# Sinkhorn scaling, GRU-conditioned experts, attention and a routed mixture-of-experts layer

A Trainium2 kernel in raw Bass, and a series of changes to it. Each change is traced through the code, then its result is given.

The kernel runs as a row of functions, each with its own buffers and blocks in which the engines work as separate instruction streams ordered by explicit semaphores. `sinkhorn` scales an exponentiated matrix, `plan_ffn_gru` applies the plan and runs a 32-step recurrence beside a feed-forward network, and `attention` walks 16 chunks of 8 batches with a softmax that subtracts its maximum. `project_and_route` adds the projection, scores 8 experts and gives every one of the 4096 tokens a row of `sorted_x`: a running `carry` plus a rank made by matmuls against `before` and `every`. The pool engine prepares the constants as a chain of steps on `made`, each step waiting for its own increment, and then scatters the rows by `slot_i` while the sync engine fills row ranges with `nobody`. `experts` loads 39 tiles of 128 rows at the addresses in `base_i`, applies the selected expert and scatters the rows to `out`.

## The inputs

The reference program's inputs, by name, type and shape:

~~~text
x: float32 [128, 32, 128]
fside_BxS_0: float32 [128, 32]
cond_1024: float32 [128, 128]
L0_ffn_gate_weight: float32 [8, 128]
L0_ffn_gate_bias: float32 [8]
L0_ffn_up_weights: float32 [8, 64, 128]
L0_ffn_down_weights: float32 [8, 128, 64]
L0_ffn_shared_up_weight: float32 [256, 128]
L0_ffn_shared_down_weight: float32 [128, 256]
L1_cond_Wz: float32 [256, 128]
L1_cond_bz: float32 [128]
L1_cond_Wr: float32 [256, 128]
L1_cond_br: float32 [128]
L1_cond_Wh: float32 [256, 128]
L1_cond_bh: float32 [128]
L1_cond_Wp: float32 [128, 128]
L1_cond_bp: float32 [128]
L1_ffn_ln1_w: float32 [128]
L1_ffn_ln1_b: float32 [128]
L1_ffn_w_qkv: float32 [128, 384]
L1_ffn_w_proj: float32 [128, 128]
L1_ffn_ln2_w: float32 [128]
L1_ffn_ln2_b: float32 [128]
L1_ffn_gate_w: float32 [128, 8]
L1_ffn_gate_b: float32 [8]
L1_ffn_w1: float32 [8, 128, 512]
L1_ffn_w2: float32 [8, 512, 128]
~~~

## The kernel

This version passes the check below. Parts that the changes do not touch are left out, as marked.

~~~python
import concourse.bass as bass
from concourse import mybir
from contextlib import ExitStack
F32 = mybir.dt.float32
BF16 = mybir.dt.bfloat16
I32 = mybir.dt.int32
ALU = mybir.AluOpType
ACT = mybir.ActivationFunctionType
AX = mybir.AxisListType
P = 128
B, N, D = 128, 32, 128
T = B * N
G = T // P
BG = P // N
MU, TOL, EPS, ITERS = 0.1, 1e-9, 1e-12, 31
class Memory:
    def __init__(self, nc, ctx):
        self.nc, self.ctx = nc, ctx
    def sb(self, name, shape, dt=F32):
        return self.ctx.enter_context(self.nc.sbuf_tensor(name, shape, dt))
    def ps(self, name, shape, dt=F32):
        return self.ctx.enter_context(self.nc.psum_tensor(name, shape, dt))
    def sem(self, name):
        return self.ctx.enter_context(self.nc.semaphore(name))
# ... lines 25 to 27 left out
    def step(self, ins):
        ins.then_inc(self.sem, 1)
        self.n = self.n + 1
        self.eng.wait_ge(self.sem, self.n)
# ... lines 32 to 35 left out
HALVES = 2
HG = G // HALVES
HBT = B // HALVES
TJ = 4
def sinkhorn(nc, io, consts, K, KT, u_last, v_last, early, x_n):
    ident, ones = consts.ident, consts.ones
    LOADS = 4
    GL, BL, W = G // LOADS, B // LOADS, T // LOADS
    TI = HG // TJ
    WIDE = 32
    with ExitStack() as ctx:
# ... lines 47 to 94 left out
        with nc.Block() as block:
            @block.sync
            def _(sp):
                sp.dma_start(r_t[:], io["r_t"]).then_inc(s["cr_in"], 16)
                sp.dma_start(c_t[:], io["cond_t"]).then_inc(s["cr_in"], 16)
                for c in range(LOADS):
                    sp.dma_start(Kv[:, c * GL:(c + 1) * GL, :], xv[:, c * GL:(c + 1) * GL, :]).then_inc(x_in[c], 16)
                for c in range(LOADS):
                    sp.dma_start(KT[:, c * W:(c + 1) * W], io["x_t"][:, c * W:(c + 1) * W]).then_inc(xt_in[c], 16)
                sp.wait_ge(u_mm[1], 2)
                sp.dma_start(early.wx[:], io["gru_wx"].rearrange("(g p) d -> p g d", p=P)).then_inc(early.gru_in, 16)
                sp.dma_start(early.wh[:], io["gru_wh"].rearrange("(g p) d -> p g d", p=P)).then_inc(early.gru_in, 16)
                sp.dma_start(early.wp[:], io["gru_wp"]).then_inc(early.gru_in, 16)
                sp.dma_start(early.bias[:], io["gru_b"]).then_inc(early.gru_in, 16)
                sp.dma_start(early.h_in[:], io["cond_t"]).then_inc(early.gru_in, 16)
                sp.dma_start(early.up[:], io["up0_t"]).then_inc(early.ffn_in, 16)
                sp.dma_start(early.down[:], io["down0_t"].rearrange("(j p) d -> p j d", p=P)).then_inc(early.ffn_in, 16)
                sp.dma_start(x_n[:], io["x_nt"]).then_inc(early.ffn_in, 16)
                sp.dma_start(early.gate_w[:], io["gate_w0_t"]).then_inc(early.gate_in, 16)
                sp.dma_start(early.gate_b[:], io["gate_b0"].broadcast_to([P, 8])).then_inc(early.gate_in, 16)
            @block.gpsimd
            def _(pool):
# ... lines 117 to 150 left out
            def _(act):
                fn = nc.scalar.activation
                for c in range(LOADS):
                    act.wait_ge(x_in[c], 16)
                    fn(K[:, c * W:(c + 1) * W], K[:, c * W:(c + 1) * W], ACT.Exp, scale=-1.0 / MU).then_inc(s["k_exp"], 1)
                for c in range(LOADS):
                    act.wait_ge(xt_in[c], 16)
                    fn(KT[:, c * W:(c + 1) * W], KT[:, c * W:(c + 1) * W], ACT.Exp, scale=-1.0 / MU).then_inc(s["kt_exp"], 1)
                act.wait_ge(s["made"], 15)
                for h in range(HALVES):
                    act.sem_inc(v_kept[h], 1)
                with nc.scalar.Fori(0, ITERS) as i:
                    act.wait_ge(s["diffed"], i + 1)
                    fn(over[:, 0, :], u_diff[:], ACT.Abs).then_inc(s["u_read"], 1)
                    act.wait_ge(s["u_read"], i + 2)
                    fn(over[:, 1, :], over[:, 0, :], ACT.Relu, bias=neg_tol[:],
                       accum_out=moved[:, bass.ds(i, 1)]).then_inc(s["judged"], 1)
                    act.wait_ge(s["judged"], i + 1)
                    for h in range(HALVES):
                        act.wait_ge(v_ready[h], i + 1)
                        nc.scalar.copy(v_hist[:, i + 1, h * HBT:(h + 1) * HBT], v_cur[:, h, :]).then_inc(v_kept[h], 1)
            @block.tensor
            def _(pe):
                mm = nc.tensor.matmul
                pe.wait_ge(s["made"], 15)
                pe.wait_ge(s["ksums"], LOADS)
                mm(ps_s[:, 0:G], same_batch[:], ksum[:], start=True, stop=True).then_inc(s["sums_mm"], 1)
# ... lines 178 to 209 left out
            def _(dve):
# ... lines 211 to 214 left out
                for n in range(LOADS):
                    dve.wait_ge(s["k_exp"], n + 1)
                    v.tensor_reduce(ksum[:, n * GL:(n + 1) * GL], Kv[:, n * GL:(n + 1) * GL, :], AX.X, ALU.add).then_inc(s["ksums"], 1)
                dve.wait_ge(s["made"], 15)
                dve.wait_ge(s["cr_in"], 32)
                dve.wait_ge(s["clear"], 1)
# ... lines 221 to 224 left out
                for h in range(HALVES):
                    gs = slice(h * HG, (h + 1) * HG)
                    tt(diagonal(h), first_u[:, gs].rearrange("p (j i) -> p j i", i=TI)[:, :, :, None].broadcast_to([P, TJ, TI, BG]),
                       own_batch[:, None, None, :].broadcast_to([P, TJ, TI, BG]), ALU.mult).then_inc(u_ready[h], 1)
                v.tensor_scalar(least[:], own_sum[:], EPS, None, ALU.mult).then_inc(s["dve"], 1)
                tt(r_sum[:], r_t[:], own_sum[:], ALU.mult).then_inc(s["dve"], 1)
                tt(r_blk[:], r_t[:, :, None].broadcast_to([P, G, BG]),
                   own_batch[:, None, :].broadcast_to([P, G, BG]), ALU.mult).then_inc(s["dve"], 1)
                c.n = c.n + 3
                v.tensor_copy(u_hist[:, 1, :], r_t[:]).then_inc(u_kept[0], 1)
                dve.wait_ge(s["dve"], c.n)
                dve.sem_inc(u_kept[1], 1)
                def scale_by_c(n):
                    dve.wait_ge(s["kt_exp"], n + 1)
                    here = KTv[:, n * BL:(n + 1) * BL, :]
                    tt(here, here, c_t[:, n * BL:(n + 1) * BL, None].broadcast_to([P, BL, N]), ALU.mult).then_inc(s["kt_scaled"], 1)
                def clamp(h, i):
                    dve.wait_ge(v_mm[h], i + 1)
# ... lines 243 to 275 left out
        with nc.Block() as block:
            @block.tensor
            def _(pe):
                nc.tensor.matmul(ps_s[0:1, 0:ITERS], ones[:, 0:1], moved[:], start=True, stop=True).then_inc(s["overs"], 1)
            @block.vector
            def _(dve):
                v = nc.vector
                c = Chain(dve, s["kdone"])
                dve.wait_ge(s["overs"], 1)
                c.step(v.tensor_scalar(still[:, 0, :], ps_s[0:1, 0:ITERS], 0.0, float(2 * ITERS), ALU.is_gt, ALU.mult))
                c.step(v.tensor_tensor(still[:, 1, :], still[:, 0, :], rounds[:], ALU.add))
                c.step(v.tensor_reduce(stop[:], still[:, 1, :], AX.X, ALU.min))
                c.step(v.tensor_scalar(stop_i[:], stop[:], float(ITERS), None, ALU.min))
                k = v.value_load(stop_i[0:1, 0:1], min_val=0, max_val=ITERS)
                c.step(v.tensor_tensor(u_last[:], u_hist[:, k + 1, :], kinv[:], ALU.mult))
                c.step(v.tensor_tensor(v_last[:], v_hist[:, k, :], c_t[:], ALU.mult))
# ... lines 292 to 307 left out
class LateWeights:
    COUNT = 6
# ... lines 310 to 317 left out
class Schedule:
    J, JR, STEPS = 6, 4, 4
    ORDER = (4, 5, 0, 1, 2, 3)
    QS = N // STEPS
    PAIRS = QS * J
    UPS_FIRST = 12
    DOWNS_FIRST = 8
    ACT_CAP = 3
    RELUS = 3
# ... lines 327 to 360 left out
def plan_ffn_gru(nc, io, consts, K, KT, u_last, v_last, pt_n, x_n, x1, ys, early, late, w1, w2, w_ready):
    ident = consts.ident
    E, GE = 8, 4
    CH = 4
    W = 512
    CB = CH * BG
    Z, R, C = range(3)
    S = Schedule()
    J, JR, STEPS, QS, PAIRS, ORDER = S.J, S.JR, S.STEPS, S.QS, S.PAIRS, S.ORDER
    SLOTS_H = S.UPS_FIRST + 2
    wx, wh, wp, bias, h_in, up, down = early.wx, early.wh, early.wp, early.bias, early.h_in, early.up, early.down
    gate_w, gate_b, prefer = early.gate_w, early.gate_b, early.prefer
    cw_d = nc.dram_tensor("cw_d", (E, T), F32, kind="Internal").ap()
    with ExitStack() as ctx:
# ... lines 375 to 416 left out
        with nc.Block() as block:
            @block.sync
            def _(sp):
# ... lines 420 to 441 left out
                sp.dma_start(late.gate_w[:], io["gate_w1"]).then_inc(late.loaded, 16)
                sp.dma_start(late.gate_b[:], io["gate_b1"].broadcast_to([P, 8])).then_inc(late.loaded, 16)
                sp.dma_start(late.ln1_wb[:], io["ln1_wb"]).then_inc(late.loaded, 16)
                sp.dma_start(late.ln2_wb[:], io["ln2_wb"]).then_inc(late.loaded, 16)
# ... lines 446 to 539 left out
            def _(act):
                fn = nc.scalar.activation
                def rectify(p):
                    act.wait_ge(h_mm, p + 1)
                    if p >= S.RELUS:
                        before = p - S.RELUS
                        if before in S.squares:
                            act.wait_ge(squared, S.squares[before])
                        else:
                            act.wait_ge(gated, S.gates[before])
                    fn(relu[:, p % S.RELUS, :], ps_h[p % 2][:], ACT.Relu).then_inc(relu_done, 1)
                def square(p):
                    act.wait_ge(relu_done, S.relus[p])
                    if p >= SLOTS_H:
                        act.wait_ge(y_mm, p - SLOTS_H + 1)
                    fn(act2[:, p % SLOTS_H, :], relu[:, p % S.RELUS, :], ACT.Square).then_inc(squared, 1)
                def ffn(ops):
                    for what, p in ops:
# ... lines 558 to 565 left out
                act.wait_ge(l_mm, G // CH)
                fn(scores[:], ps_l, ACT.Sigmoid).then_inc(scored, 1)
                for p in range(S.UPS_FIRST):
                    rectify(p)
# ... lines 570 to 575 left out
                for t in range(N):
                    q, k = divmod(t, STEPS)
                    act.wait_ge(gates_mm, t * 2 + 1)
                    fn(gate[:, R, :], ps_r[:, 0:B], ACT.Sigmoid, bias=bias[:, R:R + 1]).then_inc(r_done, 1)
                    act.wait_ge(gates_mm, t * 2 + 2)
                    fn(gate[:, Z, :], ps_z[:, 0:B], ACT.Sigmoid, bias=bias[:, Z:Z + 1]).then_inc(z_done, 1)
                    act.wait_ge(c_mm, t + 1)
                    fn(gate[:, C, :], ps_c[t % 2][:, 0:B], ACT.Tanh, bias=bias[:, C:C + 1]).then_inc(c_done, 1)
                    ops = S.act_at[t]
                    if k == STEPS - 1 and q < QS - 1:
                        ffn(ops[:1])
                        act.wait_ge(p_mm, q + 1)
                        fn(h_in[:], ps_p[:, 0:B], ACT.Tanh, bias=bias[:, 3:4]).then_inc(h_done, 1)
                        ffn(ops[1:])
                    else:
                        ffn(ops)
            @block.vector
            def _(dve):
                v = nc.vector
                tt = v.tensor_tensor
                def gating(p):
                    q, k = divmod(p, J)
                    here = act2[:, p % SLOTS_H, :]
                    if S.shared[p]:
# ... lines 600 to 602 left out
                        r = relu[:, p % S.RELUS, :]
                        tt(here, r, r, ALU.mult).then_inc(gated, 1)
                    else:
                        dve.wait_ge(squared, S.squares[p])
                        dve.wait_ge(w_back[q % 2], 32 * (q // 2) + 32)
                        tt(here, here, cw_b[:, q % 2, ORDER[k], :], ALU.mult).then_inc(gated, 1)
                def add(q):
                    dve.wait_ge(y_mm, (q + 1) * J)
# ... lines 611 to 613 left out
                for c in range(G // CH + 1):
                    if c < G // CH:
                        tt(Kv[:, c * CH:(c + 1) * CH, :], Kv[:, c * CH:(c + 1) * CH, :],
                           u_last[:, c * CH:(c + 1) * CH, None].broadcast_to([P, CH, D]), ALU.mult).then_inc(scaled, 1)
                    if c >= 1:
                        b = c - 1
                        dve.wait_ge(t_mm, b + 1)
                        tt(KT[:, b * W:(b + 1) * W].rearrange("p (b n) -> p b n", n=N),
                           ps_t[b % 2][:].rearrange("p (b n) -> p b n", n=N),
                           v_last[:, b * CB:(b + 1) * CB, None].broadcast_to([P, CB, N]), ALU.mult).then_inc(pt_ready, 1)
                c = Chain(dve, dve_s)
                dve.wait_ge(early.pref, 1)
# ... lines 626 to 715 left out
LN_EPS = 1e-5
TC = 4
CHUNKS = N // TC
# ... lines 719 to 731 left out
            def _(pe):
                for c in range(CHUNKS):
                    if c >= 2:
                        pe.wait_ge(y_out, c - 1)
                    for k in range(TC):
                        last = nc.tensor.transpose(ps_n[c % 2][:, k * D:(k + 1) * D], ys[:, c * TC + k, :], ident[:])
                    last.then_inc(y_mm, 1)
                for c in range(CHUNKS):
                    if c < 2:
                        pe.wait_ge(y_out, CHUNKS - 1 + c)
                    else:
                        pe.wait_ge(r_out, c - 1)
                    for k in range(TC):
                        last = nc.tensor.transpose(ps_n[c % 2][:, k * D:(k + 1) * D], x1[:, c * TC + k, :], ident[:])
                    last.then_inc(r_mm, 1)
                for c in range(CHUNKS):
                    pe.wait_ge(xh_done, (c + 1) * TC)
                    if c >= 2:
                        pe.wait_ge(x_out, c - 1)
                    for k in range(TC):
                        last = nc.tensor.transpose(ps_x[c % 2][:, k * B:(k + 1) * B], xh[:, c * TC + k, :], ident[:])
                    last.then_inc(x_mm, 1)
            @block.scalar
            def _(act):
                with nc.scalar.Fori(0, CHUNKS // 2) as q:
                    for k in range(2):
                        act.wait_ge(y_mm, q * 2 + k + 1)
                        nc.scalar.copy(y_nat[:, bass.ds((q * 2 + k) * TC, TC), :],
                                       ps_n[k][:].rearrange("p (t d) -> p t d", d=D)).then_inc(y_out, 1)
                def residual(c):
                    act.wait_ge(r_mm, c + 1)
                    nc.scalar.copy(rows[:, c * TC:(c + 1) * TC, RESID:RESID + D],
                                   ps_n[c % 2][:].rearrange("p (t d) -> p t d", d=D)).then_inc(r_out, 1)
                for c in range(3):
                    residual(c)
                act.wait_ge(stats, 1)
                nc.scalar.activation(st.root[:], st.var[:], ACT.Sqrt).then_inc(rooted, 1)
                for c in range(3, CHUNKS):
                    residual(c)
                act.wait_ge(late.loaded, 16 * late.COUNT)
                with nc.scalar.Fori(0, CHUNKS // 2) as q:
                    for k in range(2):
                        act.wait_ge(x_mm, q * 2 + k + 1)
                        nc.scalar.activation(xn_t[:, :, bass.ds((q * 2 + k) * TC, TC)].rearrange("p b t -> p t b"),
                                             ps_x[k][:].rearrange("p (t b) -> p t b", b=B),
                                             ACT.Identity, scale=wb[:, 0:1], bias=wb[:, 1:2]).then_inc(x_out, 1)
            @block.vector
            def _(dve):
                v = nc.vector
                with nc.vector.Fori(0, CHUNKS) as q:
                    dve.wait_ge(y_out, q + 1)
                    for k in range(TC):
                        last = v.bn_stats(st.six[:, q * TC + k, :], y_nat[:, q * TC + k, :])
                    last.then_inc(own, 1)
                c = Chain(dve, own, CHUNKS)
                dve.wait_ge(own, CHUNKS)
                st.variance(v, c)
                dve.sem_inc(stats, 1)
                dve.wait_ge(rooted, 1)
                st.inverse_root(v, c)
                for t in range(N):
                    v.tensor_scalar(xh[:, t, :], y_nat[:, t, :], st.mean[:, t:t + 1], st.rstd[:, t:t + 1],
                                    ALU.subtract, ALU.mult).then_inc(xh_done, 1)
def attention(nc, io, consts, xn_t, o_t, late):
    ident = consts.ident
    CB = 8
    NC = B // CB
    GR = CB // BG
    J, R, DK = 4, 4, 8
    CT = CB * N
    SCALE = 1.0 / float(DK) ** 0.5
    with ExitStack() as ctx:
        mem = Memory(nc, ctx)
        w_qkv = late.w_qkv
        block_mask = mem.sb("block_mask", [P, J, R])
        head_mask = mem.sb("head_mask", [P, J])
        warm = mem.sb("warm", [P, 1])
        qs = mem.sb("qs", [P, CB, N])
        km = mem.sb("km", [P, CB, J, N])
        vb = mem.sb("vb", [P, 2, CB, J, R, DK])
        most = mem.sb("most", [P, R, GR * J])
        total = mem.sb("total", [P, 2, GR * J * R])
        prob = mem.sb("prob", [P, 2, GR * J, R, N])
        prob_t = mem.sb("prob_t", [P, GR, J, P])
        ps_qk = mem.ps("ps_qk", [P, 2, CT])
        ps_v = mem.ps("ps_vv", [P, 512])
        ps_s = mem.ps("ps_ss", [P, R, 512])
        ps_t = mem.ps("ps_pt", [P, J * P])
        ps_o = mem.ps("ps_o", [P, J * P])
        names = ("masks", "qkv_mm", "s_mm", "t_mm", "o_mm", "qk_out", "v_out", "t_out", "o_out", "max_done",
                 "sub_done", "exp_done", "sum_done", "inv_done", "norm_done", "vb_clear", "begun")
        (masks, qkv_mm, s_mm, t_mm, o_mm, qk_out, v_out, t_out, o_out, max_done, sub_done, exp_done, sum_done,
         inv_done, norm_done, vb_clear, begun) = (mem.sem("t_" + n) for n in names)
        scores_view = ps_s[:, :, 0:CT].rearrange("p r (a k) -> p r a k", k=N)
        with nc.Block() as block:
            @block.gpsimd
            def _(pool):
                g = nc.gpsimd
                g.memset(vb[:], 0.0).then_inc(vb_clear, 1)
                c = Chain(pool, masks)
                c.step(g.memset(block_mask[:], 1.0))
                c.step(g.affine_select(out=block_mask[:], in_=block_mask[:], compare_op=ALU.is_ge, fill=0.0, base=0,
                                       pattern=[[-DK, J], [-J * DK, R]], channel_multiplier=1))
                c.step(g.affine_select(out=block_mask[:], in_=block_mask[:], compare_op=ALU.is_ge, fill=0.0,
                                       base=DK - 1, pattern=[[DK, J], [J * DK, R]], channel_multiplier=-1))
                with nc.gpsimd.Fori(0, NC // 2) as i:
                    for k in range(2):
                        pool.wait_ge(inv_done, i * 2 + k + 1)
                        e = prob[:, k].rearrange("p a r n -> p (a r) n")
                        g.tensor_tensor(e, e, total[:, k, :, None].broadcast_to([P, GR * J * R, N]),
                                        ALU.mult).then_inc(norm_done, 1)
            @block.tensor
            def _(pe):
# ... lines 845 to 870 left out
                def mix(c, k):
# ... lines 872 to 879 left out
                    last.then_inc(o_mm, 1)
                def body(c, k, before, after):
                    scores(c)
                    if before:
                        turn(c - 1, 1 - k)
                    if after:
                        pe.wait_ge(v_out, c + 1)
                        project(c + 1)
                    if before:
                        mix(c - 1, 1 - k)
                pe.wait_ge(late.loaded, 16 * late.COUNT)
                project(0)
                body(0, 0, False, True)
                body(1, 1, True, True)
                with nc.tensor.Fori(1, NC // 2 - 1) as i:
                    body(i * 2, 0, True, True)
                    body(i * 2 + 1, 1, True, True)
                body(NC - 2, 0, True, True)
                body(NC - 1, 1, True, False)
                turn(NC - 1, 1)
                mix(NC - 1, 1)
            @block.scalar
            def _(act):
                fn = nc.scalar.activation
                act.wait_ge(masks, 4)
                fn(warm[:], head_mask[:, 0:1], ACT.Exp)
                act.sem_inc(o_out, 1)
                act.sem_inc(t_out, 2)
                def heads_apart(c):
                    act.wait_ge(qkv_mm, c + 1)
                    nc.scalar.copy(qs[:].rearrange("p b n -> p (b n)"), ps_qk[:, 0, :])
                    for j in range(J):
                        last = fn(km[:, :, j, :], ps_qk[:, 1, :].rearrange("p (b n) -> p b n", n=N), ACT.Copy,
                                  scale=head_mask[:, j:j + 1])
                    last.then_inc(qk_out, 1)
                def turned(c):
                    for g, bank in enumerate((ps_t, ps_o)):
                        act.wait_ge(t_mm, c * GR + g + 1)
                        nc.scalar.copy(prob_t[:, g].rearrange("p j n -> p (j n)"), bank[:]).then_inc(t_out, 1)
                def output(c):
                    act.wait_ge(o_mm, c + 1)
                    nc.scalar.copy(o_t[:, :, bass.ds(c * CB, CB)].rearrange("p n b -> p b n"),
                                   ps_o[:, 0:CT].rearrange("p (b n) -> p b n", n=N)).then_inc(o_out, 1)
                def body(c, k, before, after):
                    act.wait_ge(sub_done, c + 2)
                    e = prob[:, k].rearrange("p a r n -> p (a r n)")
                    fn(e, e, ACT.Exp, scale=SCALE).then_inc(exp_done, 1)
                    if before:
                        turned(c - 1)
                    if after:
                        heads_apart(c + 1)
                    if before:
                        output(c - 1)
                heads_apart(0)
                body(0, 0, False, True)
                body(1, 1, True, True)
                with nc.scalar.Fori(1, NC // 2 - 1) as i:
                    body(i * 2, 0, True, True)
                    body(i * 2 + 1, 1, True, True)
                body(NC - 2, 0, True, True)
                body(NC - 1, 1, True, False)
                turned(NC - 1)
                output(NC - 1)
            @block.vector
            def _(dve):
                v = nc.vector
                dve.wait_ge(masks, 3)
                v.tensor_reduce(head_mask[:], block_mask[:], AX.X, ALU.add).then_inc(masks, 1)
                dve.sem_inc(sub_done, 1)
                dve.wait_ge(vb_clear, 1)
                def place_v(c, k):
# ... lines 951 to 955 left out
                    last.then_inc(v_out, 1)
                def body(c, k, before, after):
                    dve.wait_ge(s_mm, c + 1)
                    v.tensor_reduce(most[:], scores_view, AX.X, ALU.max).then_inc(max_done, 1)
# ... lines 960 to 962 left out
                    v.tensor_tensor(prob[:, k].rearrange("p a r n -> p r a n"), scores_view,
                                    most[:, :, :, None].broadcast_to([P, R, GR * J, N]), ALU.subtract).then_inc(sub_done, 1)
                    dve.wait_ge(exp_done, c + 1)
                    v.tensor_reduce(total[:, k], prob[:, k].rearrange("p a r n -> p (a r) n"), AX.X,
# ... lines 967 to 983 left out
E_MOE, HID = 8, 4 * D
TILES = T // P + E_MOE - 1
TABLE = TILES + 1
CAP = T + P
NULL = E_MOE * CAP
SLOTS = NULL + P
ROW = 272
RESID, RMS, MEAN, TOKEN = P, 2 * P, 2 * P + 1, 2 * P + 2
NOBODY = 1 << 20
PACK = 8
class Tables:
    def __init__(self, mem):
        self.slot_i = mem.sb("slot_i", [P, N], I32)
        self.fill_i = mem.sb("fill_i", [P, E_MOE], I32)
        self.base_i = mem.sb("base_i", [P, TABLE], I32)
        self.packed_i = mem.sb("packed_i", [P, TABLE // PACK], I32)
        self.nobody = mem.sb("nobody", [P, ROW])
        self.sent = mem.sem("sent")
        self.fill_known = mem.sem("fill_known")
        self.filled = mem.sem("filled")
def project_and_route(nc, io, consts, o_t, x2, rows, late, tables, sorted_x):
    ident, ones = consts.ident, consts.ones
    E = E_MOE
    GT = 8
    GROUPS = N // GT
    GC = GT // TC
    w_proj, gate_w, gate_b, ln2_wb = late.w_proj, late.gate_w, late.gate_b, late.ln2_wb
    with ExitStack() as ctx:
        mem = Memory(nc, ctx)
        six = mem.sb("six2", [P, N, 6])
        total = mem.sb("total2", [P, N])
        gap = mem.sb("gap2", [P, N])
        var = mem.sb("var2", [P, N])
        root = mem.sb("root2", [P, N])
        rstd = mem.sb("rstd2", [P, N])
        shift = mem.sb("shift2", [P, N])
        eps = mem.sb("eps2", [P, 1])
        prefer = mem.sb("prefer1", [P, E])
        before = mem.sb("before", [P, P], BF16)
        every = mem.sb("every", [P, P], BF16)
        carry = mem.sb("carry", [P, GROUPS + 1, E])
        tile_no = mem.sb("tile_no", [P, TABLE])
        tile_at = mem.sb("tile_at", [P, TABLE])
        places = mem.sb("places", [P, TABLE // PACK, PACK])
        xn = mem.sb("xn2", [P, 2, TC * B])
        logits = mem.sb("logits1", [P, N, E])
        top = mem.sb("top1", [P, N])
        eq = mem.sb("eq1", [P, N, E])
        hot = mem.sb("hot1", [P, N, E], BF16)
        slot = mem.sb("slot1", [P, N])
        count = mem.sb("count1", [P, E])
        tiles = mem.sb("tiles1", [P, E])
        tiles_i = mem.sb("tiles_i", [P, E], I32)
        tile_end = mem.sb("tile_end", [P, E])
        past = mem.sb("past", [P, TABLE, E - 1])
        gone = mem.sb("gone", [P, TABLE, E - 1])
        expert = mem.sb("expert1", [P, TABLE])
        begun = mem.sb("begun1", [P, TABLE])
        real = mem.sb("real1", [P, TABLE])
        base = mem.sb("base1", [P, TABLE])
        ps_p = [mem.ps(f"ps_pr{k}", [P, TC * D]) for k in range(2)]
        ps_x = [mem.ps(f"ps_xt{k}", [P, TC * B]) for k in range(2)]
        ps_l = mem.ps("ps_lg", [P, N, E])
        ps_r = mem.ps("ps_rank", [P, GROUPS, GT + 1, E])
        names = ("made", "p_mm", "x2_done", "own", "summed", "rooted", "xh_done", "x_mm", "xn_out", "l_mm", "hot_done", "r_mm",
                 "slots_done", "row_ends", "carried")
        made, p_mm, x2_done, own, summed, rooted, xh_done, x_mm, xn_out, l_mm, hot_done, r_mm, slots_done, row_ends, carried = (
            mem.sem("r_" + n) for n in names)
        with nc.Block() as block:
            @block.gpsimd
            def _(pool):
                g = nc.gpsimd
                c = Chain(pool, made)
                c.step(g.memset(eps[:], LN_EPS))
                c.step(g.iota(prefer[:], pattern=[[-1, E]], base=E, channel_multiplier=0,
                              allow_small_or_imprecise_dtypes=True))
                g.iota(carry[:, 0, :], pattern=[[CAP, E]], base=0, channel_multiplier=0,
                       allow_small_or_imprecise_dtypes=True).then_inc(carried, 1)
                c.step(g.memset(every[:], 1.0))
                c.step(g.memset(before[:], 1.0))
                c.step(g.affine_select(out=before[:], in_=before[:], compare_op=ALU.is_ge, fill=0.0, base=-1,
                                       pattern=[[1, P]], channel_multiplier=-1))
                c.step(g.memset(rows[:, :, TOKEN + 1:ROW], 0.0))
                c.step(g.iota(rows[:, :, TOKEN].bitcast(I32), pattern=[[1, N]], base=0, channel_multiplier=N))
                c.step(g.memset(tables.nobody[:], 0.0))
                c.step(g.memset(tables.nobody[:, TOKEN:TOKEN + 1].bitcast(I32), NOBODY))
                c.step(g.iota(tile_no[:], pattern=[[1, TABLE]], base=0, channel_multiplier=0,
                              allow_small_or_imprecise_dtypes=True))
                c.step(g.iota(tile_at[:], pattern=[[P, TABLE]], base=-NULL, channel_multiplier=0,
                              allow_small_or_imprecise_dtypes=True))
                for k in range(PACK):
                    c.step(g.memset(places[:, :, k], float(E ** k)))
                for t in range(N):
                    if t % GT == 0:
                        pool.wait_ge(row_ends, t // GT + 1)
                        pool.wait_ge(slots_done, t // GT + 1)
                    pool.wait_ge(xh_done, t + 1)
                    g.indirect_dma_start(sorted_x, bass.IndirectOffsetOnAxis(ap=tables.slot_i[:, t:t + 1], axis=0),
                                         rows[:, t, :], None).then_inc(tables.sent, 16)
            @block.tensor
            def _(pe):
# ... lines 1085 to 1089 left out
                    for k in range(TC):
                        last = mm(ps_p[c % 2][:, k * D:(k + 1) * D], o_t[:, c * TC + k, :], w_proj[:], start=True, stop=True)
                    last.then_inc(p_mm, 1)
                def turn(c):
                    pe.wait_ge(xh_done, (c + 1) * TC)
                    if c >= 2:
                        pe.wait_ge(xn_out, c - 1)
                    for k in range(TC):
                        last = nc.tensor.transpose(ps_x[c % 2][:, k * B:(k + 1) * B], rows[:, c * TC + k, 0:D], ident[:])
                    last.then_inc(x_mm, 1)
                def score(c):
                    pe.wait_ge(xn_out, c + 1)
                    for k in range(TC):
                        last = mm(ps_l[:, c * TC + k, :], xn[:, c % 2, k * B:(k + 1) * B], gate_w[:], start=True, stop=True)
                    last.then_inc(l_mm, 1)
                def rank(n):
                    pe.wait_ge(hot_done, n + 1)
                    if n == 0:
                        pe.wait_ge(made, 5)
                    pe.wait_ge(carried, n + 1)
                    here = ps_r[:, n]
                    mm(here, ident[:], carry[:, n, None, :].broadcast_to([P, GT + 1, E]), start=True, stop=False)
                    mm(here[:, 0:GT, :], before[:], hot[:, n * GT:(n + 1) * GT, :], start=False, stop=False)
                    for k in range(GT):
                        last = mm(here[:, k + 1:GT + 1, :], every[:], hot[:, n * GT + k, None, :].broadcast_to([P, GT - k, E]),
                                  start=False, stop=k == GT - 1)
                    last.then_inc(r_mm, 1)
                for n in range(GROUPS + 1):
                    for c in range(n * GC, (n + 1) * GC) if n < GROUPS else ():
                        project(c)
                    if n >= 2:
                        rank(n - 2)
                    if n >= 1:
                        for c in range((n - 1) * GC, n * GC):
                            turn(c)
                        for c in range((n - 1) * GC, n * GC):
                            score(c)
                rank(GROUPS - 1)
            @block.scalar
            def _(act):
                fn = nc.scalar.activation
                act.wait_ge(made, 1)
                for n in range(GROUPS):
                    gs = slice(n * GT, (n + 1) * GT)
                    act.wait_ge(summed, n + 1)
                    fn(root[:, gs], var[:, gs], ACT.Sqrt, bias=eps[:]).then_inc(rooted, 1)
                    act.wait_ge(row_ends, n + 1)
                    for t in range(n * GT, (n + 1) * GT):
                        fn(rows[:, t, 0:D], x2[:, t, :], ACT.Identity, scale=rstd[:, t:t + 1], bias=shift[:, t:t + 1]).then_inc(xh_done, 1)
                    for c in range(n * GC, (n + 1) * GC):
                        act.wait_ge(x_mm, c + 1)
                        if c >= 2:
                            act.wait_ge(l_mm, c - 1)
                        fn(xn[:, c % 2, :], ps_x[c % 2][:], ACT.Identity, scale=ln2_wb[:, 0:1], bias=ln2_wb[:, 1:2]).then_inc(xn_out, 1)
            @block.vector
            def _(dve):
# ... lines 1146 to 1148 left out
                def add(n):
                    for q in range(n * GC, (n + 1) * GC):
                        dve.wait_ge(p_mm, q + 1)
                        here = x2[:, q * TC:(q + 1) * TC, :]
                        tt(here, ps_p[q % 2][:].rearrange("p (t d) -> p t d", d=D), here, ALU.add).then_inc(x2_done, 1)
                    for q in range(n * GC, (n + 1) * GC):
                        dve.wait_ge(x2_done, q + 1)
# ... lines 1156 to 1178 left out
                def choose(n):
                    gs = slice(n * GT, (n + 1) * GT)
                    dve.wait_ge(l_mm, (n + 1) * GC)
                    if n == 0:
                        dve.wait_ge(made, 2)
                    c.step(tt(logits[:, gs, :], ps_l[:, gs, :], gate_b[:, None, :].broadcast_to([P, GT, E]), ALU.add))
                    c.step(v.tensor_reduce(top[:, gs], logits[:, gs, :], AX.X, ALU.max))
                    c.step(tt(eq[:, gs, :], logits[:, gs, :], top[:, gs, None].broadcast_to([P, GT, E]), ALU.is_equal))
                    c.step(tt(eq[:, gs, :], eq[:, gs, :], prefer[:, None, :].broadcast_to([P, GT, E]), ALU.mult))
                    c.step(v.tensor_reduce(top[:, gs], eq[:, gs, :], AX.X, ALU.max))
                    tt(hot[:, gs, :], eq[:, gs, :], top[:, gs, None].broadcast_to([P, GT, E]), ALU.is_equal).then_inc(hot_done, 1)
                def place(n):
                    gs = slice(n * GT, (n + 1) * GT)
                    dve.wait_ge(r_mm, n + 1)
                    v.tensor_copy(carry[:, n + 1, :], ps_r[:, n, GT, :]).then_inc(carried, 1)
                    if n == GROUPS - 1:
                        dve.wait_ge(carried, GROUPS + 1)
                        v.tensor_copy(tables.fill_i[:], carry[:, GROUPS, :]).then_inc(tables.fill_known, 1)
                    c.step(tt(eq[:, gs, :], ps_r[:, n, 0:GT, :], hot[:, gs, :], ALU.mult))
                    c.step(v.tensor_reduce(slot[:, gs], eq[:, gs, :], AX.X, ALU.add))
                    v.tensor_copy(tables.slot_i[:, gs], slot[:, gs]).then_inc(slots_done, 1)
                add(0)
                moments(0)
                scales(0)
                for n in range(GROUPS):
                    if n + 1 < GROUPS:
                        add(n + 1)
                        moments(n + 1)
                        scales(n + 1)
                    choose(n)
                    place(n)
                dve.wait_ge(made, 11 + PACK)
                c.step(tt(count[:], carry[:, GROUPS, :], carry[:, 0, :], ALU.subtract))
                c.step(ts(tiles_i[:], count[:], float(P - 1), None, ALU.add))
                c.step(ts(tiles_i[:], tiles_i[:], P.bit_length() - 1, None, ALU.logical_shift_right))
                c.step(v.tensor_copy(tiles[:], tiles_i[:]))
                c.step(v.tensor_tensor_scan(out=tile_end[:], data0=ones[:, 0:E], data1=tiles[:], initial=0.0,
                                            op0=ALU.mult, op1=ALU.add))
                c.step(tt(past[:], tile_end[:, None, 0:E - 1].broadcast_to([P, TABLE, E - 1]),
                          tile_no[:, :, None].broadcast_to([P, TABLE, E - 1]), ALU.is_le))
                c.step(tt(gone[:], past[:], tiles[:, None, 0:E - 1].broadcast_to([P, TABLE, E - 1]), ALU.mult))
                c.step(v.tensor_reduce(begun[:], gone[:], AX.X, ALU.add))
                c.step(v.tensor_reduce(expert[:], past[:], AX.X, ALU.add))
                c.step(ts(real[:], tile_no[:], tile_end[:, E - 1:E], None, ALU.is_lt))
                c.step(stt(base[:], begun[:], -float(P), tile_at[:], ALU.mult, ALU.add))
                c.step(stt(base[:], expert[:], float(CAP), base[:], ALU.mult, ALU.add))
                c.step(tt(base[:], base[:], real[:], ALU.mult))
                c.step(ts(tables.base_i[:], base[:], float(NULL), None, ALU.add))
                c.step(tt(places[:], places[:], expert[:].rearrange("p (w k) -> p w k", k=PACK), ALU.mult))
                c.step(v.tensor_reduce(count[:, 0:TABLE // PACK], places[:], AX.X, ALU.add))
                c.step(v.tensor_copy(tables.packed_i[:], count[:, 0:TABLE // PACK]))
            @block.sync
            def _(sp):
                sp.wait_ge(made, 9)
                sp.dma_start(sorted_x[NULL:SLOTS, :], tables.nobody[:]).then_inc(tables.filled, 16)
                sp.wait_ge(tables.fill_known, 1)
                for e in range(E):
                    at = sp.value_load(tables.fill_i[0:1, e:e + 1], min_val=0, max_val=NULL - P)
                    sp.dma_start(sorted_x[bass.ds(at, P), :], tables.nobody[:]).then_inc(tables.filled, 16)
def experts(nc, io, consts, late, tables, w1, w2, w_ready, sorted_x):
    ident = consts.ident
    ln2_wb = late.ln2_wb
    E = E_MOE
    Q = HID // P
    BUFS = 8
    NEAR = 3
    out = io["out"].rearrange("b t d -> (b t) d")
    with ExitStack() as ctx:
        mem = Memory(nc, ctx)
        xt = mem.sb("xt", [P, BUFS, ROW])
        x_t = mem.sb("xT", [P, 2, P])
        w1_near = mem.sb("w1_near", [P, NEAR, HID])
# ... lines 1251 to 1262 left out
        with nc.Block() as block:
            @block.sync
            def _(sp):
                sp.wait_ge(tables.sent, 16 * N)
                sp.wait_ge(tables.filled, 16 * (E + 1))
                for d in range(TILES):
                    k = d % BUFS
                    at = sp.value_load(tables.base_i[0:1, d:d + 1], min_val=0, max_val=NULL)
                    if d >= BUFS:
                        sp.wait_ge(stored[k], 16 * (d // BUFS))
                    sp.dma_start(xt[:, k, :], sorted_x[bass.ds(at, P), :]).then_inc(loaded[k], 16)
            @block.gpsimd
            def _(pool):
                for d in range(TILES):
                    k = d % BUFS
                    pool.wait_ge(y_out, d + 1)
                    nc.gpsimd.indirect_dma_start(out, bass.IndirectOffsetOnAxis(ap=xt[:, k, TOKEN:TOKEN + 1].bitcast(I32), axis=0),
                                                 yb[:, k, :], None, bounds_check=T - 1, oob_is_err=False).then_inc(stored[k], 16)
                for k in range(BUFS):
                    pool.wait_ge(stored[k], 16 * ((TILES - 1 - k) // BUFS + 1))
# ... lines 1283 to 1321 left out
            def _(act):
                fn = nc.scalar.activation
                def plain(d):
                    act.wait_ge(x_mm, d + 1)
                    if d >= 2:
                        act.wait_ge(h_mm, d - 1)
                    fn(x_t[:, d % 2, :], ps_x[d % 2][:, 0:P], ACT.Identity, scale=ln2_wb[:, 0:1],
                       bias=ln2_wb[:, 1:2]).then_inc(x_out, 1)
                def curve(d):
                    act.wait_ge(h_mm, d + 1)
                    if d >= 2:
                        act.wait_ge(y_mm, d - 1)
                    fn(hid_t[:, d % 2].rearrange("p q n -> p (q n)"), ps_h[d % 2][:], ACT.Gelu_apprx_tanh).then_inc(h_out, 1)
                plain(0)
                plain(1)
                for d in range(TILES):
                    curve(d)
                    if d + 2 < TILES:
                        plain(d + 2)
# ... lines 1341 to 1373 left out
def adaln_ffn(nc, io):
    with ExitStack() as ctx:
# ... lines 1376 to 1384 left out
        sorted_x = nc.dram_tensor("sorted_x", (SLOTS, ROW), F32, kind="Internal").ap()
# ... lines 1386 to 1401 left out
def kernel(**inputs):
# ... lines 1403 to 1435 left out
    io = {k[3:]: nc.dram_tensor(k, v.shape, F32, kind="ExternalInput").ap() for k, v in laid.items()}
    io["out"] = nc.dram_tensor("out", (B, N, D), F32, kind="ExternalOutput").ap()
# ... lines 1438 to 1440 left out
~~~

## The check

Each version is built for the chip and then run in the instruction-level simulator with its race detector on. The run must end, and the outputs must be finite and agree with the reference within bounds. A version can fail by a data race (a PSUM bank conflict among them), a semaphore race, a deadlock, NaN or inf, wrong values, a read of memory that it has not written, or a refusal by the build. The simulator fills memory that was never written with NaN and refuses most reads of bytes that still belong to an earlier tile.

## Change 1, to the kernel above

This one passes the check and is taken as given; some later changes start from it.

~~~diff
--- before.py
+++ after.py
@@ -1019,8 +1019,7 @@
         shift = mem.sb("shift2", [P, N])
         eps = mem.sb("eps2", [P, 1])
         prefer = mem.sb("prefer1", [P, E])
-        before = mem.sb("before", [P, P], BF16)
-        every = mem.sb("every", [P, P], BF16)
+        before = mem.sb("before", [P, P])
         carry = mem.sb("carry", [P, GROUPS + 1, E])
         tile_no = mem.sb("tile_no", [P, TABLE])
         tile_at = mem.sb("tile_at", [P, TABLE])
@@ -1029,7 +1028,7 @@
         logits = mem.sb("logits1", [P, N, E])
         top = mem.sb("top1", [P, N])
         eq = mem.sb("eq1", [P, N, E])
-        hot = mem.sb("hot1", [P, N, E], BF16)
+        hot = mem.sb("hot1", [P, N, E])
         slot = mem.sb("slot1", [P, N])
         count = mem.sb("count1", [P, E])
         tiles = mem.sb("tiles1", [P, E])
@@ -1059,7 +1058,6 @@
                               allow_small_or_imprecise_dtypes=True))
                 g.iota(carry[:, 0, :], pattern=[[CAP, E]], base=0, channel_multiplier=0,
                        allow_small_or_imprecise_dtypes=True).then_inc(carried, 1)
-                c.step(g.memset(every[:], 1.0))
                 c.step(g.memset(before[:], 1.0))
                 c.step(g.affine_select(out=before[:], in_=before[:], compare_op=ALU.is_ge, fill=0.0, base=-1,
                                        pattern=[[1, P]], channel_multiplier=-1))
@@ -1105,13 +1103,13 @@
                 def rank(n):
                     pe.wait_ge(hot_done, n + 1)
                     if n == 0:
-                        pe.wait_ge(made, 5)
+                        pe.wait_ge(made, 4)
                     pe.wait_ge(carried, n + 1)
                     here = ps_r[:, n]
                     mm(here, ident[:], carry[:, n, None, :].broadcast_to([P, GT + 1, E]), start=True, stop=False)
                     mm(here[:, 0:GT, :], before[:], hot[:, n * GT:(n + 1) * GT, :], start=False, stop=False)
                     for k in range(GT):
-                        last = mm(here[:, k + 1:GT + 1, :], every[:], hot[:, n * GT + k, None, :].broadcast_to([P, GT - k, E]),
+                        last = mm(here[:, k + 1:GT + 1, :], ones[:], hot[:, n * GT + k, None, :].broadcast_to([P, GT - k, E]),
                                   start=False, stop=k == GT - 1)
                     last.then_inc(r_mm, 1)
                 for n in range(GROUPS + 1):
@@ -1207,7 +1205,7 @@
                         scales(n + 1)
                     choose(n)
                     place(n)
-                dve.wait_ge(made, 11 + PACK)
+                dve.wait_ge(made, 10 + PACK)
                 c.step(tt(count[:], carry[:, GROUPS, :], carry[:, 0, :], ALU.subtract))
                 c.step(ts(tiles_i[:], count[:], float(P - 1), None, ALU.add))
                 c.step(ts(tiles_i[:], tiles_i[:], P.bit_length() - 1, None, ALU.logical_shift_right))
@@ -1229,7 +1227,7 @@
                 c.step(v.tensor_copy(tables.packed_i[:], count[:, 0:TABLE // PACK]))
             @block.sync
             def _(sp):
-                sp.wait_ge(made, 9)
+                sp.wait_ge(made, 8)
                 sp.dma_start(sorted_x[NULL:SLOTS, :], tables.nobody[:]).then_inc(tables.filled, 16)
                 sp.wait_ge(tables.fill_known, 1)
                 for e in range(E):
~~~

## Change 2, on top of change 1

~~~diff
--- before.py
+++ after.py
@@ -1103,7 +1103,7 @@
                 def rank(n):
                     pe.wait_ge(hot_done, n + 1)
                     if n == 0:
-                        pe.wait_ge(made, 4)
+                        pe.wait_ge(made, 5)
                     pe.wait_ge(carried, n + 1)
                     here = ps_r[:, n]
                     mm(here, ident[:], carry[:, n, None, :].broadcast_to([P, GT + 1, E]), start=True, stop=False)
~~~

The change raises the wait on `made` in `rank` from 4 to 5, in the version where `every` no longer exists. Two things are to be checked: whether the pool engine reaches the fifth step on `made` without needing anything that follows `rank(0)`, and whether a `made` value of 5 implies that the `affine_select` on `before` has completed.

In the version it starts from, the pool's steps on `made` run: `eps`, `prefer`, the memset of `before`, its `affine_select`, then `g.memset(rows[:, :, TOKEN + 1:ROW], 0.0)` as the fifth. Up to there the pool waits only on its own chain; its first wait on another engine, `pool.wait_ge(row_ends, t // GT + 1)`, stands after all 18 steps. What follows `rank(0)`, namely `r_mm`, `place(0)` and `slots_done`, is needed on the pool engine only by the scatters behind that point. The fifth increment therefore comes without the tensor engine's help, and the wait for 5 ends.

`step` attaches the increment to the instruction and then runs `self.eng.wait_ge(self.sem, self.n)`. The pool thus passes `made` 4, which the `affine_select` itself posts, before it starts the fifth step. A value of 5 means that the select has completed. The matmul reading `before` follows that wait on the same queue, and the seed `carry[:, 0, :]` keeps its separate wait, `pe.wait_ge(carried, n + 1)`. The new wait asks for one step more than the data needs.

Verdict: it passes the check.

Result: the version passed the check.

## Change 3, to the kernel above

~~~diff
--- before.py
+++ after.py
@@ -1105,7 +1105,7 @@
                 def rank(n):
                     pe.wait_ge(hot_done, n + 1)
                     if n == 0:
-                        pe.wait_ge(made, 5)
+                        pe.wait_ge(made, 4)
                     pe.wait_ge(carried, n + 1)
                     here = ps_r[:, n]
                     mm(here, ident[:], carry[:, n, None, :].broadcast_to([P, GT + 1, E]), start=True, stop=False)
~~~

The change lowers the wait on `made` in `rank` from 5 to 4, leaving the pool engine's sequence of steps as it was. Two things are to be checked: whether the memset of `every` is complete when `made` reaches 4, and whether the `affine_select` that finishes `before` is ordered ahead of the matmul that reads `before`.

The pool's steps on `made` run: `eps` is 1, `prefer` is 2, `c.step(g.memset(every[:], 1.0))` is 3, the memset of `before` is 4 and its `affine_select` is 5. The iota into `carry` between steps 2 and 3 counts on `carried` instead. `step` waits for each increment before the next instruction, so at 4 both memsets have completed and `every` is ready.

The select reads `before` and writes it back in place, and the increment it posts is the fifth. `rank(0)` now passes at the fourth. Its other waits do not make up for that: `carried` 1 comes from the iota ahead of step 3, and `hot_done` 1 comes from `choose(0)`, whose own wait on the pool is `dve.wait_ge(made, 2)`.

With `made` at 4, the second matmul of `rank(0)` may read `before` while the select is still writing it. Entries not yet masked hold 1.0, so a rank would count rows that do not come earlier. This read races with that write.

Verdict: it fails with a data race.

Result: the version failed with a data race.

~~~text
RaceCondition: Single-core race (core 0)
READ(before) without proper synchronization with prior op WRITE(before) which is Pool instruction #140, but this READ is only synchronized with Pool instructions through #139.
Prior Instruction I-3558 :  PL TensorScalarAffineSelect wait:S[r_made]>=4 out=[dt.bfloat16@before_set:[[128, 128], [1, 128]]] in=[R[Pool_zero], dt.bfloat16@before_set:[[128, 128], [1, 128]]] base=-1 pattern=[[1, 128]] channel_multiplier=-1 compare_op=AluOpType.is_ge fill_value=nan  update:S[r_made]++1
Current Instruction I-3779 :  PE Matmult out=[dt.float32@ps_rank_set:[[288, 128], [1, 64]]] in=[dt.bfloat16@hot1_set:[[256, 128], [1, 64]], dt.bfloat16@before_set:[[128, 128], [1, 128]]] start_tensor_calc=False stop_tensor_calc=False tile_size=(128, 128) tile_position=(0, 0) 
~~~

## Change 4, on top of change 1

~~~diff
--- before.py
+++ after.py
@@ -1227,7 +1227,7 @@
                 c.step(v.tensor_copy(tables.packed_i[:], count[:, 0:TABLE // PACK]))
             @block.sync
             def _(sp):
-                sp.wait_ge(made, 8)
+                sp.wait_ge(made, 9)
                 sp.dma_start(sorted_x[NULL:SLOTS, :], tables.nobody[:]).then_inc(tables.filled, 16)
                 sp.wait_ge(tables.fill_known, 1)
                 for e in range(E):
~~~

The change raises the sync engine's wait on `made` from 8 to 9 before its first store of `tables.nobody`, in the version without `every`. Two things are to be checked: whether both memsets of `tables.nobody` are complete when `made` reaches 9, and whether the pool engine reaches that step without waiting on anything the sync engine's stores signal through `tables.filled`.

In the version it starts from, `made` counts `eps`, `prefer`, two steps on `before`, two on `rows`, then `c.step(g.memset(tables.nobody[:], 0.0))` as 7 and the memset of its `TOKEN` column as 8. Step 9 is the iota into `tile_no`. Because `step` makes the pool wait for each increment before the next instruction, the pool starts step 9 only after `made` has reached 8. At 9 both writes of `tables.nobody` have completed, and the sync engine's nine stores read finished data.

Ahead of step 9 the pool waits only on `made`, which its own steps raise. Its first wait on another engine is on `row_ends`, after all 18 steps. `tables.filled` receives 9 stores times 16, or 144, and the shown wait for that total, `sp.wait_ge(tables.filled, 16 * (E + 1))`, is on the sync engine in `experts`. No edge leads from these stores back to the iota, so the wait for 9 ends and the first store merely waits for one pool step more.

Verdict: it passes the check.

Result: the version passed the check.
